# A change to a kernel

A Trainium2 kernel in raw Bass for eight cores. Each change is traced through the code before it is run; then its result is given, and at the end why.

## The inputs

From the reference program:

~~~python
kernel_name = 'mk_macaron_d1_jaxref_1024_4c98e2'
~~~

The reference program's inputs, by name, type and shape, before any split over the cores:

~~~text
L0_attn_x: float32 [8, 2048, 1024]
L0_attn_W_qkv: float32 [1024, 3072]
L0_attn_b_qkv: float32 [3072]
L0_attn_A_qkv: float32 [1024, 8]
L0_attn_B_qkv: float32 [8, 3072]
L0_attn_W_proj: float32 [1024, 1024]
L0_attn_b_proj: float32 [1024]
L0_attn_A_proj: float32 [1024, 8]
L0_attn_B_proj: float32 [8, 1024]
L0_ffn_cn_w1: float32 [1024, 1024]
L0_ffn_cn_b1: float32 [1024]
L0_ffn_cn_w2: float32 [1024, 512]
L0_ffn_cn_b2: float32 [512]
L0_ffn_cn_w3: float32 [512, 256]
L0_ffn_cn_b3: float32 [256]
L0_ffn_cn_w4: float32 [256, 1]
L0_ffn_cn_b4: float32 [1]
L0_ffn_gc_w1: float32 [1024, 512]
L0_ffn_gc_b1: float32 [512]
L0_ffn_gc_w2: float32 [512, 256]
L0_ffn_gc_b2: float32 [256]
L0_ffn_gc_w3: float32 [256, 1]
L0_ffn_gc_b3: float32 [1]
L0_ffn_adaptive_range: float32 [1]
~~~

## The kernel

This version passes the check below. Parts that the changes do not touch are left out, as marked.

~~~python
import numpy as np
import concourse.bass as bass
import concourse.mybir as mybir
from concourse.bass_utils import run_bass_kernel_spmd
F32 = mybir.dt.float32
BF16 = mybir.dt.bfloat16
I32 = mybir.dt.int32
AF = mybir.ActivationFunctionType
ALU = mybir.AluOpType
AX = mybir.AxisListType
SBUF_BASE = 16512
SBUF_END = 229376
N_CORES = 8
T = 2048
D = 1024
CH = 8
TL = 128
NT = 16
SL = 256
NSL = 8
QBL = 512
NQB = 4
KT = 16
H = 16
NPP = NQB * CH
TABLE_LN_EXP = 6
TABLE_GELU = 10
COL_B1, COL_A1, COL_GT, COL_T0, COL_GB3, COL_B4 = range(6)
RSQRT_SEED = 1597463007.0
class Sems:
    def __init__(self, nc):
        self.nc = nc
        self.by_name = {}
    def __call__(self, name):
        if name not in self.by_name:
            self.by_name[name] = self.nc.alloc_semaphore(name)
        return self.by_name[name]
def uv(s, *ps):
    return [("uv", s, p) for p in ps] if s < NSL else []
LAST = (NSL - 1, 2)
def net(s, c, fill=((), (), ())):
    return [("l2", s, c), *fill[0], ("l3", s, c), *fill[1], ("l4", s, c), *fill[2]]
def mid_order():
    yield from mid_head()
    for b in (0, 1):
        for i in range(8):
            yield "mv", b, i
            if b and i in (1, 5):
                yield ("selk" if i == 1 else "selq"), 0
    for b in (2, 3):
        yield "low", b
        for p in range(CH):
            yield "mk", b, p
            if b == 2 and p in (2, 6):
                yield ("selk" if p == 2 else "selq"), 1
        for p in range(CH):
            yield "mq", b, p
            if p == 3:
                yield "selk", b
        for i in range(8):
            yield "mv", b, i
            if i == 3:
                yield "selq", b
def mid_head():
    for b in (0, 1):
        yield "low", b
        for p in range(CH):
            yield "mk", b, p
    for b in (0, 1):
        for p in range(CH):
            yield "mq", b, p
OUT = {x: i for i, x in enumerate(x for x in mid_order() if x[0] in ("mk", "mq", "mv"))}
HEAD = list(mid_head())
TAIL = {8: (1, 1, 1, 1, 2, 2, 2, 2, 2), 9: (1, 1, 2, 2, 3, 8), 10: (1, 1, 1)}
def tail_fill(t):
    n = sum(sum(TAIL[u]) for u in TAIL if u < t)
    for k in TAIL[t]:
        yield HEAD[n:n + k]
        n += k
def tensor_turn(f, t):
    nets = [(t - 1 - c, c) for c in range(3) if 0 <= t - 1 - c < NSL]
    if LAST in nets:
        yield from [("th", 0), ("th", 1)]
    if f == "f1" and t in TAIL:
        gaps = list(tail_fill(t))
        for i, (s, c) in enumerate(nets):
            yield from net(s, c, gaps[3 * i:3 * i + 3])
        return
    fill = {0: (uv(t, 0), uv(t, 1), uv(t, 2)), 1: (uv(t, 3), uv(t, 4), []), 2: (uv(t, 5), uv(t, 6), uv(t, 7))}
    for s, c in nets:
        yield from net(s, c, fill[c])
def tensor_order(f):
    if f == "f1":
        yield from [("tp", 0), ("tp", 1), *uv(0, 0, 1, 2, 3, 4, 5, 6, 7), ("tp", 2), ("gs", 0), ("gs", 1), ("gs", 2),
                    ("tp", 3), *uv(1, 0, 1, 2, 3), ("gs", 3), ("tp", 4), *uv(1, 4, 5), ("gs", 4), ("tp", 5),
                    *uv(1, 6, 7), ("gs", 5)]
        yield from net(0, 0, (uv(2, 0), uv(2, 1), [("gs", 6), ("gs", 7), *uv(2, 2)]))
        yield from [*uv(2, 3, 4), ("gs", 8), ("gs", 9), *uv(2, 5)]
        yield from net(1, 0, (uv(2, 6), uv(2, 7), [("gs", 10), ("gs", 11)]))
        yield from [*(("gs", t) for t in range(12, 16)), ("gc",)]
        yield from net(2, 0, (uv(3, 0), uv(3, 1), uv(3, 2, 3)))
        yield from net(0, 1, (uv(3, 4), uv(3, 5), []))
        yield from net(1, 1, (uv(3, 6), uv(3, 7), []))
        yield from net(0, 2)
    else:
        yield from [*uv(0, 0, 1, 2, 3), ("gs", 11), ("proj", 24), ("proj", 25), *uv(0, 4), ("proj", 26), ("proj", 27),
                    *uv(0, 5), ("proj", 28), ("proj", 29), ("gs", 12), *uv(0, 6), ("proj", 30), ("proj", 31), ("gs", 13),
                    *uv(0, 7), *uv(1, 0, 1, 2), ("gs", 14), ("gs", 15)]
        yield from net(0, 0, (uv(1, 3), uv(1, 4), [("gc",)]))
        yield from [*uv(1, 5, 6, 7), *uv(2, 0, 1, 2)]
        yield from net(1, 0, (uv(2, 3), uv(2, 4), uv(2, 5)))
        yield from net(0, 1, (uv(2, 6), uv(2, 7), []))
        yield from tensor_turn(f, 3)
    for t in range(4, NSL + 3):
        yield from tensor_turn(f, t)
    if f == "f1":
        yield from list(mid_order())[len(HEAD):]
def scalar_turn(f, t):
    if f == "f2" and t == NSL + 3:
        yield from [("pc", NSL - 1, 0), ("pc", NSL - 1, 1)]
    gaps = [[]] * 9
    if f == "f1" and t in TAIL:
        gaps = [[]] * (9 - len(TAIL[t])) + list(tail_fill(t))
    for c in range(3):
        if 0 <= t - 1 - c < NSL:
            yield from net(t - 1 - c, c, gaps[3 * c:3 * c + 3])
        if c == 0:
            if 0 <= t - 3 < NSL:
                yield from [("g", t - 3, 2, 0), ("g", t - 3, 2, 1)]
            if (t - 3, 2) == LAST:
                yield from [("he", 0), ("he", 1)]
                if f == "f2":
                    yield from [("pc", NSL - 2, 0), ("pc", NSL - 2, 1)]
            if t < NSL:
                yield "g", t, 0, 0
        elif c == 1:
            if 0 <= t - 1 < NSL:
                yield from [("g", t - 1, 1, 0), ("g", t - 1, 1, 1)]
            if t < NSL:
                yield "g", t, 0, 1
        else:
            if t < NSL:
                yield from [("v", t, 0), ("v", t, 1)]
            if f == "f1" and 0 <= t - 4 < NSL:
                yield from [("n2ap", 2 * t - 8), ("n2ap", 2 * t - 7)]
def scalar_order(f):
    if f == "f1":
        yield from [("ap", 0), ("xe", 0), ("ap", 1), ("xe", 1), ("g", 0, 0, 0), ("g", 0, 0, 1), ("v", 0, 0), ("ap", 2),
                    ("ap", 3), ("v", 0, 1), ("xe", 2), ("xe", 3), ("ap", 4), ("ap", 5), ("g", 1, 0, 0), ("xe", 4),
                    ("g", 1, 0, 1), ("xe", 5), ("ap", 6), ("v", 1, 0), ("ap", 7), ("v", 1, 1), ("ap", 8)]
        yield from net(0, 0, ([("ap", 9)], [("ap", 10)], [("g", 2, 0, 0)]))
        yield from [("ap", 11), ("g", 2, 0, 1), ("v", 2, 0), ("ap", 12), ("ap", 13)]
        yield from net(1, 0, ([("ap", 14)], [("v", 2, 1)], [("ap", 15)]))
        yield "gc",
        yield from net(2, 0, ([("g", 0, 1, 0)], [("g", 0, 1, 1)], [("g", 1, 1, 0), ("g", 1, 1, 1), ("g", 3, 0, 0)]))
        yield from net(0, 1, ([], [("v", 3, 0)], [("g", 3, 0, 1)]))
        yield from net(1, 1, ([], [("v", 3, 1)], [("g", 0, 2, 0), ("g", 0, 2, 1)]))
        yield from [("g", 2, 1, 0), ("g", 2, 1, 1)]
        yield from net(0, 2)
    else:
        yield from [("g", 0, 0, 0), ("g", 0, 0, 1), ("v", 0, 0), ("ap3", 12), ("ap3", 13), ("v", 0, 1), ("ap3", 14),
                    ("ap3", 15), ("g", 1, 0, 0)]
        yield from net(0, 0)
        yield from [("gc",), ("g", 1, 0, 1), ("v", 1, 0), ("g", 0, 1, 0), ("g", 0, 1, 1), ("v", 1, 1)]
        yield from [*net(1, 0), ("g", 2, 0, 0)]
        yield from [*net(0, 1), ("g", 1, 1, 0), ("g", 1, 1, 1), ("g", 2, 0, 1), ("v", 2, 0), ("v", 2, 1)]
        yield from scalar_turn(f, 3)
    for t in range(4, NSL + 4):
        yield from scalar_turn(f, t)
    if f == "f1":
        yield from list(mid_order())[len(HEAD):]
def vector_turn(f, t):
    if t == NSL + 1:
        yield "w", NSL - 1
    if 0 <= t - 4 < NSL:
        yield "out", t - 4
    if f == "f1" and t == NSL:
        yield "tq",
    if t < NSL:
        yield "u", t, 0
    if 0 <= t - 1 < NSL:
        yield "z", t - 1, 1
    if f == "f1" and 0 <= t - 4 < NSL and t < NSL + 1:
        yield "n2st", t - 4
    if t < NSL:
        yield "u", t, 1
    if 0 <= t - 2 < NSL:
        yield "z", t - 2, 2
    if f == "f1" and 0 <= t - 4 < NSL and t >= NSL + 1:
        yield "n2st", t - 4
def vector_order(f):
    if f == "f1":
        yield from [("st", 0), ("st", 1), ("rs", 0), ("neg", 0), ("neg", 1), ("u", 0, 0), ("u", 0, 1), ("st", 2),
                    ("st", 3), ("rs", 1), ("st", 4), ("st", 5), ("rs", 2), ("u", 1, 0), ("u", 1, 1), ("st", 6),
                    ("st", 7), ("rs", 3), ("st", 8), ("st", 9), ("rs", 4), ("u", 2, 0), ("st", 10), ("st", 11),
                    ("rs", 5), ("u", 2, 1), ("st", 12), ("st", 13), ("rs", 6), ("st", 14), ("st", 15), ("rs", 7),
                    ("gm",), ("gc",), ("z", 0, 1), ("u", 3, 0), ("z", 1, 1), ("u", 3, 1), ("z", 0, 2), ("z", 2, 1), ("z", 1, 2)]
    else:
        yield from [("u", 0, 0), ("u", 0, 1), *(("proj", gi) for gi in range(24, 28)), ("rs3", 12),
                    *(("proj", gi) for gi in range(28, 32)), ("rs3", 14), ("u", 1, 0), ("gs", 11), ("gm",),
                    ("u", 1, 1), ("gc",), ("z", 0, 1), ("u", 2, 0),
                    ("z", 1, 1), ("u", 2, 1), ("z", 0, 2)]
        yield from vector_turn(f, 3)
    for t in range(4, NSL + 4):
        yield from vector_turn(f, t)
def sync_turn(f, t):
    if 0 <= t - 3 < NSL and (t - 3, 2) != LAST:
        yield from [("h", t - 3, 2, 0), ("h", t - 3, 2, 1)]
    if t < NSL:
        yield "h", t, 0, 0
    if 0 <= t - 1 < NSL:
        yield from [("h", t - 1, 1, 0), ("h", t - 1, 1, 1)]
    if t < NSL:
        yield "h", t, 0, 1
    if f == "f1" and 0 <= t - 4 < NSL:
        yield from [("n2x", 2 * t - 8), ("n2x", 2 * t - 7)]
def sync_order(f):
    if f == "f1":
        yield from [("h", 0, 0, 0), ("h", 0, 0, 1), ("h", 1, 0, 0), ("h", 1, 0, 1), ("xt", 6), ("xt", 7), ("xt", 8),
                    ("h", 2, 0, 0), ("xt", 9), ("h", 2, 0, 1), *(("xt", t) for t in range(10, 16)), ("h", 0, 1, 0),
                    ("h", 0, 1, 1), ("h", 1, 1, 0), ("h", 1, 1, 1), ("h", 3, 0, 0), ("h", 3, 0, 1), ("h", 0, 2, 0),
                    ("h", 0, 2, 1), ("h", 2, 1, 0), ("h", 2, 1, 1)]
    else:
        yield from [("h", 0, 0, 0), ("h", 0, 0, 1), ("x2", 12), ("x2", 13), ("x2", 14), ("x2", 15),
                    ("h", 1, 0, 0), ("h", 1, 0, 1)]
        yield from [("h", 0, 1, 0), ("h", 0, 1, 1), ("h", 2, 0, 0), ("h", 1, 1, 0), ("h", 1, 1, 1), ("h", 2, 0, 1)]
        yield from sync_turn(f, 3)
    for t in range(4, NSL + 4):
        yield from sync_turn(f, t)
def places(steps):
    return {x: i for i, x in enumerate(steps)}
ST = ("f1", "f2")
NET = {f: places(x[1:] for x in tensor_order(f) if x[0] == "l2") for f in ST}
ZED = {f: places(x[1:] for x in vector_order(f) if x[0] == "z") for f in ST}
IN_PLACE = (NSL - 2, 2)
IN_ZT = {f: [x for x in ZED[f] if x != IN_PLACE] for f in ST}
BEFORE = {f: {b: a for a, b in zip(IN_ZT[f], IN_ZT[f][1:])} for f in ST}
USE = {f: places((x[1], x[2] - 1) if x[0] == "z" else (x[1], 2) for x in vector_order(f) if x[0] in ("z", "out")) for f in ST}
GEL = {f: [{x[1:3]: n + 1 for n, x in enumerate(x for x in scalar_order(f) if x[0] == "g" and x[3] == i)}
           for i in range(2)] for f in ST}
NETS = {f: list(NET[f]) for f in ST}
def build_program():
    nc = bass.Bass("TRN2", target_bir_lowering=False)
    sem = Sems(nc)
    def din(name, shape):
        return nc.dram_tensor(name, list(shape), F32, kind="ExternalInput").ap()
    xs = din("xs", [NT, 2, 128, 512])
    pack = din("pack", [128, 19])
    b1r = din("b1r", [2, 128, 512])
    bpr = din("bpr", [2, 128, 512])
    Wqk = din("Wqk", [8, 4, 128, 512])
    Wva = din("Wva", [2, 8, 128, 512])
    Aqp = din("Aqp", [128, CH * 8])
    BBq = din("BBq", [128, D])
    Wpj = din("Wpj", [128, CH * D])
    ApT = din("ApT", [8, D])
    Bpj = din("Bpj", [8, D])
    cw1 = din("cw1", [2, 8, 128, 512])
    cw2 = din("cw2", [8, 128, 512])
    cw3 = din("cw3", [2, 128, 512])
    gw1 = din("gw1", [8, 128, 512])
    gw2 = din("gw2", [2, 128, 512])
    y = nc.dram_tensor("y", [NT, 2, 128, 512], F32, kind="ExternalOutput").ap()
    x1d = nc.dram_tensor("x1d", [NT, 2, 128, 512], F32, kind="Internal").ap()
    x2d = nc.dram_tensor("x2d", [NT, 2, 128, 512], F32, kind="Internal").ap()
    def rows(dram):
        return dram.rearrange("b p f -> p b f")
    def cut(sb):
        return sb.rearrange("p (b f) -> p b f", f=512)
    def at(name, shape, dtype, off):
        size = int(np.prod(shape[1:])) * mybir.dt.size(dtype)
        assert SBUF_BASE + off + size <= SBUF_END, (name, off, size)
        return nc.alloc_sbuf_tensor_at(name, list(shape), dtype, offset=SBUF_BASE + off)
    class Region:
        def __init__(self, start, end):
            self.off, self.end = start, end
        def new(self, name, shape, dtype):
            t = at(name, shape, dtype, self.off)
            self.off += (int(np.prod(shape[1:])) * mybir.dt.size(dtype) + 31) // 32 * 32
            assert self.off <= self.end, name
            return t
    KB1 = 1024
    rc = Region(0, 3392)
    cols = rc.new("cols", [128, 8], F32)
    cpool = rc.new("cpool", [128, 8], F32)
    ones_c = rc.new("ones_c", [128, 64], BF16)
    selq = rc.new("selq", [128, 128], BF16)
    biasP = rc.new("biasP", [128, H // 2], F32)
    sq32 = rc.new("sq32", [32, 32], F32)
    sq32b = rc.new("sq32b", [32, 32], F32)
    bmax = rc.new("bmax", [16, 8], F32)
    pk = rc.new("pk", [128, 19], F32)
    w4b = rc.new("w4b", [128, 2], BF16)
    gw3rep = rc.new("gw3rep", [128, 2 * 128], BF16)
    gcs = rc.new("gcs", [128, NT * CH], F32)
    gcsum = rc.new("gcsum", [128, CH], F32)
    gcbf = rc.new("gcbf", [128, CH], BF16)
    hg1 = rc.new("hg1bf", [128, 4], BF16)
    hg2 = rc.new("hg2bf", [128, 2], BF16)
    st6 = [rc.new("st6_%d" % i, [128, 12], F32) for i in range(2)]
    Aq_sb = rc.new("Aq_sb", [128, CH * 8], BF16)
    mv = rc.new("mv", [128, 2 * NT], F32)
    rs = rc.new("rs", [128, NT], F32)
    nmr = rc.new("nmr", [128, NT], F32)
    mv2 = rc.new("mv2", [128, 2 * NT], F32)
    rs2 = rc.new("rs2", [128, NT], F32)
    nmr2 = rc.new("nmr2", [128, NT], F32)
    nh = rc.new("nh", [128, 2], F32)
    nt1 = rc.new("nt1", [128, 2], F32)
    ny = rc.new("ny", [128, 2], F32)
    nv = rc.new("nv", [128, 2], F32)
    th = rc.new("th", [128, 8], F32)
    be = rc.new("be", [128, 8], F32)
    al = rc.new("al", [128, 8], F32)
    g1 = rc.new("g1", [128, 2], F32)
    c1 = rc.new("c1", [128, 2], F32)
    q1 = rc.new("q1", [128, 2], F32)
    q2 = rc.new("q2", [128, 2], F32)
    kA = rc.new("kA", [128, 2], F32)
    kH = rc.new("kH", [128, 2], F32)
    kB = rc.new("kB", [128, 2], F32)
    kN = rc.new("kN", [128, 2], F32)
    kP = rc.new("kP", [128, 2], F32)
    kM = rc.new("kM", [128, 2], F32)
    b2s, b3s, gb1s, gb2s, w4c, gw3c, ar, b4, gb3 = [
        pk[:, lo:hi] for lo, hi in ((0, 4), (4, 6), (6, 10), (10, 12), (12, 14), (14, 16), (16, 17), (17, 18), (18, 19))]
    def kb(name, shape, dtype, off):
        return at(name, shape, dtype, 3392 + int((off - 4) * KB1))
    XT = kb("XT", [128, NQB * CH * QBL], BF16, 4)
    WO = {"f1": (36, 44), "f2": (106, 114)}
    wcn1 = {f: [kb(f + "wcn1_%d" % h, [128, 4 * D], BF16, WO[f][h]) for h in range(2)] for f in ST}
    wneg = {f: kb(f + "wneg", [128, 4 * D], BF16, 52) for f in ST}
    wcn2 = kb("wcn2", [128, CH * 512], BF16, 60)
    wcn3 = kb("wcn3", [128, 4 * 256], BF16, 68)
    B1O = {"f1": 70, "f2": 134}
    B1 = {f: kb(f + "B1", [128, D], F32, B1O[f]) for f in ST}
    UVO = {"f1": (74, 90, 106, 122), "f2": (138, 154, 74, 170)}
    UV = {f: [kb(f + "uv%d" % i, [128, 4 * D], F32, UVO[f][i]) for i in range(4)] for f in ST}
    ZO = {"f1": 138, "f2": 186}
    zt = {f: [kb(f + "zt%d" % i, [128, D], F32, ZO[f] + 4 * i) for i in range(2)] for f in ST}
    HO = {"f1": 146, "f2": 122}
    hb = {f: [kb(f + "hb%d" % i, [128, D], BF16, HO[f] + 2 * i) for i in range(4)] for f in ST}
    HTO = {"f1": 154, "f2": 36}
    hT = {f: [kb(f + "hT%d" % i, [128, CH * SL], BF16, HTO[f] + 4 * i) for i in range(4)] for f in ST}
    XLO = {"f1": (170, 174, 178, 182), "f2": (194, 198, 90, 94)}
    xl = {f: [kb(f + "xl%d" % i, [128, D], F32, XLO[f][i]) for i in range(4)] for f in ST}
    OTO = {"f1": 186, "f2": 98}
    ot = {f: [kb(f + "ot%d" % i, [128, D], F32, OTO[f] + 4 * i) for i in range(2)] for f in ST}
    H2O = {"f1": 200, "f2": 202}
    h2b = {f: [kb(f + "h2b%d" % i, [128, 4 * SL], BF16, H2O[f] + 2 * i) for i in range(2)] for f in ST}
    H3O = {"f1": 204, "f2": 130}
    h3b = {f: [kb(f + "h3b%d" % i, [128, 2 * SL], BF16, H3O[f] + i) for i in range(2)] for f in ST}
    GWO = {"f1": (122, 130), "f2": (170, 178)}
    wgc1 = {f: kb(f + "wgc1", [128, CH * 512], BF16, GWO[f][0]) for f in ST}
    wgc2 = {f: kb(f + "wgc2", [128, 4 * 256], BF16, GWO[f][1]) for f in ST}
    xlp = xl["f1"] + ot["f1"] + zt["f1"]
    xn = [kb("xn%d" % i, [128, D], BF16, 194 + 2 * i) for i in range(3)]
    xnp = xn + [kb("xnp%d" % i, [128, D], BF16, 132 + 2 * i) for i in range(3)] + [
        kb("xnq%d" % i, [128, D], BF16, 162 + 2 * i) for i in range(4)]
    NXP = len(xnp)
    ident = kb("ident", [128, 128], BF16, 208)
    Wk = kb("Wk", [128, CH * D], BF16, 74)
    Wq = kb("Wq", [128, CH * D], BF16, 90)
    Wv = kb("Wv", [128, CH * D], BF16, 122)
    KB = [kb("K%d" % b, [128, CH * QBL], BF16, o) for b, o in enumerate((36, 44, 170, 186))]
    QB = [kb("Q%d" % b, [128, CH * QBL], BF16, o) for b, o in enumerate((106, 114, 178, 194))]
    vals = kb("vals", [128, KT * D], BF16, 138)
    tq = [kb("tq%d" % i, [128, QBL], BF16, 52 + i) for i in range(2)]
    sqs = [kb("sqs0", [128, 4 * QBL], BF16, 202), kb("sqs1", [128, 4 * QBL], BF16, 70)]
    Ball = kb("Ball", [128, D], BF16, 206)
    ones_f = kb("ones_f", [1, 128], F32, 56)
    wpf = kb("wpf", [128, CH * D], F32, 4)
    Wp = kb("Wp", [128, CH * D], BF16, 74)
    PT = [kb("PT%d" % i, [128, 2 * QBL], BF16, 122 + 2 * i) for i in range(4)]
    rec = [kb("rec%d" % i, [128, QBL], F32, 202 + 2 * i) for i in range(2)]
    ApT_sb = kb("ApT_sb", [8, D], BF16, 70)
    Bp_sb = kb("Bp_sb", [8, D], BF16, 72)
    BP = kb("BP", [128, D], F32, 130)
    xr = [kb("xr%d" % i, [128, D], F32, o) for i, o in enumerate((90, 94, 102, 44, 48))]
    xn3 = [kb("xn3_%d" % i, [128, D], BF16, 98 + 2 * i) for i in range(2)]
    PS = nc.alloc_psum_tensor("PS", [128, 4096], F32)
    consts = (1e-5, 0.125, 2.0, 0.5, 1.0 / D, -0.5)
    for i, cv in enumerate(consts):
        nc.const_aps.register(F32, cv, cpool[:, i:i + 1])
    def col(i):
        return cols[:, i:i + 1]
    def w1_at(kc, m):
        return (m // 2) * 2048 + kc * 256 + (m % 2) * 128
    def xt_tile(t):
        b, o = t // 4, (t % 4) * TL
        return XT[:, b * 4096:(b + 1) * 4096].rearrange("p (c t) -> p c t", c=CH)[:, :, o:o + TL]
    def xt_chunk(t, kc):
        o = (t // 4) * 4096 + kc * QBL + (t % 4) * TL
        return XT[:, o:o + TL]
    def pairs(buf, s):
        return buf[:, 2 * s:2 * s + 2]
    def one(buf, t):
        return buf[:, t:t + 1]
    LNO = {"f1": 1, "n2": 2, "f2": 3}
    NTP = 6
    LOADS_B1 = {"f1": 1, "f2": 2}
    def wait_xt(eng, t, stage):
        if stage == "f1" and t < NTP:
            eng.wait_ge(sem("xe"), t + 1)
        else:
            eng.wait_ge(sem("xT%d" % t), 16 * (LNO[stage] - (t < NTP)))
    def load_global_weights(eng, f):
        eng.dma_start(cut(wgc1[f][:]), rows(gw1)).then_inc(sem(f + "gw"), 16)
        eng.dma_start(cut(wgc2[f][:]), rows(gw2)).then_inc(sem(f + "gw"), 16)
    FFN_GW = 16 * 2
    L2B = (2048, 2560)
    L3B, STB = 3072, 3584
    GCB = STB + 128
    L4B = L3B
    TPB = (2048, 1024)
    HPB = 2048
    def v_weights(f, kc, h):
        j = (kc + 4) % 8
        if 2 <= j < 6:
            return wneg[f][:, h * 2048 + (j - 2) * 512:h * 2048 + (j - 1) * 512]
        return wcn1[f][h][:, j * 512:(j + 1) * 512]
    def pe_ffn(pe, f):
        for what, *of in tensor_order(f):
            if what == "tp":
                t, = of
                pe.wait_ge(sem("f1ap"), t + 1)
                if t == 0:
                    pe.wait_ge(sem("ident"), 1)
                if t >= 2:
                    pe.wait_ge(sem("xe"), t)
                for c in range(CH):
                    o = TPB[t == 1] + c * TL
                    mm = pe.matmul(PS[0:128, o:o + TL], xnp[t % NXP][:, c * 128:(c + 1) * 128], ident[:],
                                   start=True, stop=True)
                mm.then_inc(sem("tp"), 1)
            elif what == "gs":
                t, = of
                if f == "f1":
                    pe.wait_ge(sem("f1ap"), t + 1)
                    pe_gs(pe, xnp[t % NXP], STB + t * CH)
                else:
                    pe.wait_ge(sem("f2ap"), t + 1)
                    if t == 11:
                        pe.wait_ge(sem("t_norm"), NPP)
                    pe_gs(pe, xn3[t % 2], STB + t * CH)
            elif what == "proj":
                gi, = of
                if gi == 24:
                    pe.wait_ge(sem("t_norm"), NPP)
                if gi >= 26:
                    pe.wait_ge(sem("p_ev"), gi - 1)
                pe_proj(pe, gi, L2B[gi % 2])
            elif what == "uv":
                s, p = of
                q, h = divmod(p, 2)
                i, w = q % 2, q // 2
                o = 1024 * (q % 2) + 512 * h
                if s == 0 and q == 0:
                    pe.wait_ge(sem(f + "w1_%d" % h), 16)
                    if f == "f2" and h == 0:
                        pe.wait_ge(sem("t_exp"), NPP * KT)
                if s == 0 and w == 1:
                    pe.wait_ge(sem(f + "neg"), h + 1)
                if h == 0 and w == 0:
                    wait_xt(pe, 2 * s + i, f)
                    if s:
                        pe.wait_ge(sem(f + "ve"), 2 * s - 1 + i)
                if h == 0 and w == 1:
                    pe.wait_ge(sem(f + "ue"), 2 * s + i + 1)
                for kc in range(CH):
                    rhs = v_weights(f, kc, h) if w else wcn1[f][h][:, kc * 512:(kc + 1) * 512]
                    mm = pe.matmul(PS[0:128, o:o + 512], xt_chunk(2 * s + i, kc), rhs,
                                   start=(kc == 0), stop=(kc == CH - 1))
                if h == 1:
                    mm.then_inc(sem(f + "uv"), 1)
            elif what == "th":
                i, = of
                k = NET[f][LAST]
                pe.wait_ge(sem(f + "h%d" % i), GEL[f][i][LAST])
                pe.wait_ge(sem(f + "h2"), 4 * k)
                pe.wait_ge(sem(f + "th"), k)
                for c in range(CH):
                    o = HPB + D * i + c * TL
                    mm = pe.matmul(PS[0:128, o:o + TL], hb[f][2 * (k % 2) + i][:, c * 128:(c + 1) * 128], ident[:],
                                   start=True, stop=True)
                mm.then_inc(sem("hp"), 1)
            elif what == "l2":
                s, c = of
                k = NET[f][s, c]
                if k == 0:
                    if f == "f1":
                        pe.wait_ge(sem("w23"), 32)
                        pe.wait_ge(sem("xe"), NTP)
                    else:
                        pe.wait_ge(sem("p_ev"), NPP)
                if (s, c) == LAST:
                    pe.wait_ge(sem("he"), 2 * ST.index(f) + 2)
                for i in range(2):
                    if (s, c) != LAST:
                        pe.wait_ge(sem(f + "hT%d%d" % (k % 4, i)), 16 * (k // 4 + 1))
                for m in range(4):
                    o = L2B[m // 2] + (m % 2) * SL
                    if k and m % 2 == 0:
                        pe.wait_ge(sem(f + "h2"), 4 * (k - 1) + m + 2)
                    for kc in range(CH):
                        mm = pe.matmul(PS[0:128, o:o + SL], wcn2[:, kc * 512 + m * 128:kc * 512 + (m + 1) * 128],
                                       hT[f][k % 4][:, kc * SL:(kc + 1) * SL], start=(kc == 0), stop=(kc == CH - 1))
                    if m % 2 == 1:
                        mm.then_inc(sem(f + "l2"), 1)
            elif what == "l3":
                k = NET[f][tuple(of)]
                pe.wait_ge(sem(f + "h2"), 4 * (k + 1))
                if k:
                    pe.wait_ge(sem(f + "th"), k)
                for m in range(2):
                    for kc in range(4):
                        mm = pe.matmul(PS[0:128, L3B + m * SL:L3B + (m + 1) * SL],
                                       wcn3[:, kc * 256 + m * 128:kc * 256 + (m + 1) * 128],
                                       h2b[f][k % 2][:, kc * SL:(kc + 1) * SL], start=(kc == 0), stop=(kc == 3))
                mm.then_inc(sem(f + "l3"), 1)
            elif what == "l4":
                k = NET[f][tuple(of)]
                pe.wait_ge(sem(f + "h3"), 2 * (k + 1))
                if k == 0:
                    pe.wait_ge(sem("consts"), 2)
                for i in range(2):
                    for kc in range(2):
                        mm = pe.matmul(PS[0:128, L4B + i:L4B + i + 1], h3b[f][k % 2][:, kc * SL + i * TL:kc * SL + (i + 1) * TL],
                                       w4b[:, kc:kc + 1], start=(kc == 0), stop=(kc == 1))
                mm.then_inc(sem(f + "l4"), 1)
            elif what in ("low", "mk", "mq", "mv", "selk", "selq"):
                pe_mid(pe, what, *of)
            else:
                pe.wait_ge(sem(f + "gc"), 1)
                pe.wait_ge(sem(f + "gw"), FFN_GW)
                for mg in range(4):
                    for kc in range(CH):
                        mm = pe.matmul(PS[0:128, GCB + mg:GCB + mg + 1],
                                       wgc1[f][:, kc * 512 + mg * 128:kc * 512 + (mg + 1) * 128],
                                       gcbf[:, kc:kc + 1], start=(kc == 0), stop=(kc == CH - 1))
                mm.then_inc(sem(f + "g_pe"), 1)
                pe.wait_ge(sem(f + "g_act"), 4)
                for mg in range(2):
                    for kc in range(4):
                        mm = pe.matmul(PS[0:128, GCB + 4 + mg:GCB + 5 + mg],
                                       wgc2[f][:, kc * 256 + mg * 128:kc * 256 + (mg + 1) * 128],
                                       hg1[:, kc:kc + 1], start=(kc == 0), stop=(kc == 3))
                mm.then_inc(sem(f + "g_pe"), 1)
                pe.wait_ge(sem(f + "g_act"), 6)
                for kc in range(2):
                    mm = pe.matmul(PS[0:128, GCB + 6:GCB + 7], gw3rep[:, kc * 128:(kc + 1) * 128], hg2[:, kc:kc + 1],
                                   start=(kc == 0), stop=(kc == 1))
                mm.then_inc(sem(f + "g_pe"), 1)
    def pe_gs(pe, src, o):
        for c in range(CH):
            mm = pe.matmul(PS[0:128, o + c:o + c + 1], src[:, c * 128:(c + 1) * 128], ones_c[:, 0:1],
                           start=True, stop=True)
        mm.then_inc(sem("gs"), 1)
    def act_ffn(act, f):
        if f == "f1":
            act.wait_ge(sem("pk"), 16)
        load_table(act, TABLE_GELU)
        for what, *of in scalar_order(f):
            if what == "ap":
                t, = of
                act.wait_ge(sem("f1rs"), t // 2 + 1)
                if t >= NXP:
                    wait_xt(act, t - NXP, "f1")
                    act.wait_ge(sem("gs"), t - NXP + 1)
                act.activation(xnp[t % NXP][:], xlp[t % 8][:], AF.Identity, bias=one(nmr, t), scale=one(rs, t)
                               ).then_inc(sem("f1ap"), 1)
            elif what == "he":
                i, = of
                k = NET[f][LAST]
                act.wait_ge(sem("hp"), 2 * ST.index(f) + i + 1)
                act.wait_ge(sem(f + "l2"), 2 * (k - 3))
                out = hT[f][k % 4][:].rearrange("p (c t) -> p c t", c=CH)[:, :, i * TL:(i + 1) * TL]
                act.activation(out, PS[0:128, HPB + D * i:HPB + D * (i + 1)].rearrange("p (c t) -> p c t", c=CH), AF.Copy
                               ).then_inc(sem("he"), 1)
            elif what == "pc":
                s, i = of
                t = 2 * s + i
                act.wait_ge(sem("kc"), s - NSL + 3)
                act.wait_ge(sem(f + "xl%d" % (t % 4)), 16 * (t // 4 + 1))
                act.wait_ge(sem(f + "out"), t - 1)
                for to, of_, b, m in TWIST:
                    last = act.activation(ot[f][i][:, to:to + 256], xl[f][t % 4][:, of_:of_ + 256], AF.Identity,
                                          bias=one(m, i), scale=one(b, i))
                last.then_inc(sem("pc"), 1)
            elif what == "ap3":
                t, = of
                act.wait_ge(sem("n2rs"), NSL + t // 2 - 5)
                act.wait_ge(sem("gs"), NT + t - 1)
                wait_xt(act, t - 2, "f2")
                act.activation(xn3[t % 2][:], xr[slot(t)][:], AF.Identity, bias=one(nmr, t), scale=one(rs, t)
                               ).then_inc(sem("f2ap"), 1)
            elif what == "xe":
                t, = of
                act.wait_ge(sem("tp"), t + 1)
                act.activation(xt_tile(t), PS[0:128, TPB[t == 1]:TPB[t == 1] + D].rearrange("p (c t) -> p c t", c=CH), AF.Copy
                               ).then_inc(sem("xe"), 1)
            elif what == "n2ap":
                t, = of
                act.wait_ge(sem("n2rs"), t // 2 + 1)
                if t >= 3:
                    wait_xt(act, t - 3, "n2")
                else:
                    act.wait_ge(sem("gs"), NT)
                    wait_xt(act, NT - 1, "f1")
                act.activation(xn[t % 3][:], xl["f1"][t % 4][:], AF.Identity, bias=one(nmr2, t), scale=one(rs2, t)
                               ).then_inc(sem("n2ap"), 1)
            elif what == "v":
                s, i = of
                act.wait_ge(sem(f + "uv"), 4 * s + 2 + i + 1)
                if s >= 4:
                    act.wait_ge(sem(f + "z"), 2 * ZED[f][s - 4, 2] + 2)
                if s == 3:
                    act.wait_ge(sem(f + "g_pe"), 3)
                    if f == "f1":
                        for t in range(NT - 3, NT):
                            wait_xt(act, t, "f1")
                act.activation(UV[f][s % 4][:, (2 + i) * D:(3 + i) * D], PS[0:128, 1024 * i:1024 * (i + 1)], AF.Copy
                               ).then_inc(sem(f + "ve"), 1)
            elif what == "g":
                s, c, i = of
                k = NET[f][s, c]
                if c == 0:
                    act.wait_ge(sem(f + "ue"), 2 * s + i + 1)
                    src = UV[f][s % 4][:, i * D:(i + 1) * D]
                else:
                    j = ZED[f][s, c]
                    act.wait_ge(sem(f + "z"), 2 * j + i + 1)
                    src = UV[f][s % 4][:, (2 + i) * D:(3 + i) * D] if (s, c) == IN_PLACE else zt[f][i][:]
                if k >= 2:
                    act.wait_ge(sem(f + "hT%d%d" % ((k - 2) % 4, i)), 16 * ((k - 2) // 4 + 1))
                act.activation(hb[f][2 * (k % 2) + i][:], src, AF.Gelu).then_inc(sem(f + "h%d" % i), 1)
            elif what == "l2":
                k = NET[f][tuple(of)]
                if k >= 2:
                    act.wait_ge(sem(f + "l3"), k - 1)
                for m in range(4):
                    act.wait_ge(sem(f + "l2"), 2 * k + m // 2 + 1)
                    o = L2B[m // 2] + (m % 2) * SL
                    act.activation(h2b[f][k % 2][:, m * SL:(m + 1) * SL], PS[0:128, o:o + SL], AF.Gelu,
                                   bias=b2s[:, m:m + 1]).then_inc(sem(f + "h2"), 1)
            elif what == "l3":
                k = NET[f][tuple(of)]
                act.wait_ge(sem(f + "l3"), k + 1)
                if k >= 2:
                    act.wait_ge(sem(f + "l4"), k - 1)
                for m in range(2):
                    act.activation(h3b[f][k % 2][:, m * SL:(m + 1) * SL], PS[0:128, L3B + m * SL:L3B + (m + 1) * SL],
                                   AF.Gelu, bias=b3s[:, m:m + 1]).then_inc(sem(f + "h3"), 1)
            elif what == "l4":
                k = NET[f][tuple(of)]
                act.wait_ge(sem(f + "l4"), k + 1)
                if k >= 4:
                    act.wait_ge(sem(f + "cc"), USE[f][NETS[f][k - 4]] + 1)
                act.activation(th[:, 2 * (k % 4):2 * (k % 4) + 2], PS[0:128, L4B:L4B + 2], AF.Tanh, bias=col(COL_B4),
                               scale=0.5).then_inc(sem(f + "th"), 1)
            elif what in ("low", "mk", "mq", "mv", "selk", "selq"):
                act_mid(act, what, *of)
            else:
                act.wait_ge(sem(f + "g_pe"), 1)
                for mg in range(4):
                    act.activation(hg1[:, mg:mg + 1], PS[0:128, GCB + mg:GCB + mg + 1], AF.Gelu,
                                   bias=gb1s[:, mg:mg + 1]).then_inc(sem(f + "g_act"), 1)
                act.wait_ge(sem(f + "g_pe"), 2)
                for mg in range(2):
                    act.activation(hg2[:, mg:mg + 1], PS[0:128, GCB + 4 + mg:GCB + 5 + mg], AF.Gelu,
                                   bias=gb2s[:, mg:mg + 1]).then_inc(sem(f + "g_act"), 1)
                act.wait_ge(sem(f + "g_pe"), 3)
                act.activation(col(COL_GT), PS[0:128, GCB + 6:GCB + 7], AF.Tanh, bias=col(COL_GB3), scale=0.5
                               ).then_inc(sem(f + "g_act"), 1)
    def dve_stats(dve, src, mean_var, t):
        st = st6[t % 2]
        for h in range(2):
            dve.bn_stats(st[:, 6 * h:6 * h + 6], src[:, 512 * h:512 * h + 512])
        dve.drain()
        dve.bn_aggr(mean_var[:, 2 * t:2 * t + 2], st[:, 0:12])
# ... lines 681 to 710 left out
    def dve_coupling(dve, f, k, out):
        dve.wait_ge(sem(f + "th"), k + 1)
        dve.drain()
        return dve.tensor_scalar(out, th[:, 2 * (k % 4):2 * (k % 4) + 2], col(COL_B1), col(COL_A1), ALU.mult, ALU.add)
    TWIST = ((0, 512, kB, kP), (256, 768, kN, kM), (512, 0, kN, kM), (768, 256, kB, kP))
    def dve_ffn(dve, f):
# ... lines 717 to 724 left out
        for what, *of in vector_order(f):
# ... lines 726 to 738 left out
            elif what == "gs":
                t, = of
                dve.wait_ge(sem("gs"), 2 * NT)
                dve.tensor_copy(gcs[:, t * CH:NT * CH], PS[0:128, STB + t * CH:STB + NT * CH])
            elif what == "proj":
                gi, = of
# ... lines 745 to 749 left out
            elif what == "u":
                s, i = of
                dve.wait_ge(sem(f + "uv"), 4 * s + i + 1)
                if s == 0:
                    dve.wait_ge(sem(f + "B1"), 16 * LOADS_B1[f])
# ... lines 755 to 757 left out
            elif what == "gm":
                src = gcs[:]
                if f == "f1":
                    dve.wait_ge(sem("gs"), NT)
                    src = PS[0:128, STB:STB + NT * CH]
                dve.drain()
                dve.reduce_sum(gcsum[:], src.rearrange("p (t c) -> p c t", t=NT), axis=AX.X)
# ... lines 765 to 772 left out
            elif what == "z":
# ... lines 774 to 777 left out
                U = [UV[f][s % 4][:, i * D:(i + 1) * D] for i in range(2)]
                V = [UV[f][s % 4][:, (2 + i) * D:(3 + i) * D] for i in range(2)]
# ... lines 780 to 812 left out
            elif what == "w":
                s, = of
                bes = pairs(be, s % 4)
                for i in range(2):
                    U, V = [UV[f][s % 4][:, n * D:(n + 1) * D] for n in (i, 2 + i)]
# ... lines 818 to 867 left out
    def dve_neg(dve, f, q):
        dve.wait_ge(sem(f + "w1_%d" % q), 16)
        dve.tensor_scalar_mul(wneg[f][:, q * 2048:(q + 1) * 2048], wcn1[f][q][:, 1024:3072], -1.0
                              ).then_inc(sem(f + "neg"), 1)
# ... lines 872 to 915 left out
    def store_x(pool, f, t):
        dst = x1d if f == "f1" else y
        pool.wait_ge(sem(f + "out"), t + 1)
        pool.dma_start(rows(dst[t]), cut(xl[f][t % 4][:])).then_inc(sem(f + "st%d" % (t % 4)), 16)
    LOWB, KSB, QSB = 3584, 2048, 2560
    BD_PROD, BD_NORM, BD_ROW, BD_BC, BD_BIAS = range(1, 6)
    def group(p):
        return 32 * (p % 4)
    def pe_mid(pe, what, b, *of):
# ... lines 925 to 937 left out
        elif what in ("mk", "mq"):
# ... lines 939 to 952 left out
            pe.matmul(PS[0:128, o:o + QBL], Ball[g:g + 9, c:c + 128], tq[b % 2][g:g + 9, :],
                      start=False, stop=True, tile_position=(g, 0)).then_inc(sem("o_mm"), 1)
        elif what == "mv":
            i, = of
# ... lines 957 to 965 left out
            pe.matmul(PS[0:128, o:o + 512], tq[b % 2][g:g + 9, kt * 128:(kt + 1) * 128], Ball[g:g + 9, 512:1024],
                      start=False, stop=True, tile_position=(g, 0)).then_inc(sem("o_mm"), 1)
        else:
            w = 0 if what == "selk" else 1
# ... lines 970 to 980 left out
    def pe_bound(pe):
        pe.wait_ge(sem("bound"), BD_ROW)
        pe.matmul(PS[0:128, LOWB:LOWB + H // 2], ones_f[:], sq32b[0:1, 16:16 + H // 2], start=True, stop=True
                  ).then_inc(sem("bound"), 1)
    def act_mid(act, what, b, *of):
# ... lines 986 to 992 left out
        elif what in ("mk", "mq", "mv"):
# ... lines 994 to 1019 left out
    def dve_squares(dve, b, w):
        what, src = ("mq", QB[b]) if w else ("mk", KB[b])
        for h in range(2):
            i = 4 * b + 2 * w + h
            dve.wait_ge(sem("ev"), OUT[what, b, 4 * h + 3] + 1)
            if i >= 2:
                dve.wait_ge(sem("sel"), i - 1)
            part = src[:, h * 4 * QBL:(h + 1) * 4 * QBL]
            dve.tensor_tensor(sqs[h][:], part, part, ALU.mult).then_inc(sem("sqd"), 1)
    def dve_bmax(dve, b, w):
        bank = QSB if w else KSB
        dve.wait_ge(sem("sel"), 4 * b + 2 * w + 2)
        dve.reduce_max(bmax[0:16, 4 * w + b:4 * w + b + 1], PS[0:16, bank:bank + QBL], axis=AX.X
                       ).then_inc(sem("bmx"), 1)
# ... lines 1034 to 1055 left out
    TASK = 10
    PARTS = {8: (0, 1, 2, 3), 12: (4, 5, 6, 7)}
    PARTS_LAST = {4: (0, 1, 2, 3), 8: (4, 5, 6, 7)}
    def slot(t):
        return t % 3 if t < 14 else t - 11
    def parts(pp):
        return PARTS_LAST if pp == NPP - 1 else PARTS
    def pv_bank(pp):
        return 2048 + 1024 * (pp % 2)
    def free_bank(pp):
        return pv_bank(pp + 1)
    def gs_of(pp):
        return (pp - 11) // 2 if pp >= 11 and pp % 2 == 1 else None
    def pe_merge(pe, kc):
        for half in range(2):
            o = free_bank(kc) + 512 * half
            pe.wait_ge(sem("ap"), 32)
            pe.matmul(PS[0:128, o:o + 512], ApT_sb[0:8, kc * 128:(kc + 1) * 128],
                      Bp_sb[0:8, half * 512:(half + 1) * 512], start=True, stop=True).then_inc(sem("wb_mm"), 1)
    def dve_merge(dve, kc):
        dve.wait_ge(sem("wpf%d" % (kc // 2)), 16)
        for half in range(2):
            o = free_bank(kc) + 512 * half
            to = kc * D + half * 512
            dve.wait_ge(sem("wb_mm"), 2 * kc + half + 1)
            dve.scalar_tensor_tensor(Wp[:, to:to + 512], PS[0:128, o:o + 512], 2.0, wpf[:, to:to + 512],
                                     ALU.mult, ALU.add).then_inc(sem("wb"), 1)
    def pe_proj(pe, gi, o, parts=range(CH)):
        t, half = divmod(gi, 2)
        qb, tt = divmod(t, 4)
        for kc in parts:
            mm = pe.matmul(PS[0:128, o:o + 512], QB[qb][:, kc * QBL + tt * TL:kc * QBL + (tt + 1) * TL],
                           Wp[:, kc * D + half * 512:kc * D + (half + 1) * 512], start=(kc == 0), stop=(kc == CH - 1))
        if kc == CH - 1:
            mm.then_inc(sem("p_mm"), 1)
# ... lines 1091 to 1110 left out
    def pe_attn(pe):
        pe.wait_ge(sem("ev"), 24 * NQB)
        pe.wait_ge(sem("bound"), BD_BIAS)
        for g in range(NPP * KT + 2):
            if g >= 2:
                pe.wait_ge(sem("t_exp"), g - 1)
            if g < NPP * KT:
# ... lines 1118 to 1120 left out
                for h in range(2):
                    ko = p * QBL + (kt % 4) * 128
                    mm = pe.matmul(PS[0:128, s0 + 512 * h:s0 + 512 * h + QBL],
                                   KB[kt // 4][64 * h:64 * h + 64, ko:ko + 128],
                                   QB[qb][64 * h:64 * h + 64, p * QBL:(p + 1) * QBL],
                                   start=True, stop=True, tile_position=(64 * h, 0))
                mm.then_inc(sem("t_st"), 1)
            if g < 2:
# ... lines 1129 to 1166 left out
    def act_attn(act):
        act.wait_ge(sem("bound"), BD_BIAS)
        for g in range(NPP * KT):
            pp = g // KT
            p = pp % CH
            s0 = 1024 * (g % 2)
            act.wait_ge(sem("t_st"), g + 1)
            act.activation(PT[g % 4][:], PS[0:128, s0:s0 + 1024], AF.Exp, bias=biasP[:, p:p + 1], scale=0.125
                           ).then_inc(sem("t_exp"), 1)
# ... lines 1176 to 1205 left out
    def load_x1(sp, t):
        if t < 3:
            sp.wait_ge(sem("wb"), 2 * CH)
        elif t < 14:
            sp.wait_ge(sem("x2st%d" % ((t - 3) % 2)), 16 * ((t - 3) // 2 + 1))
        else:
            sp.wait_ge(sem("t_st"), (NPP - 1) * KT + 8)
        sp.wait_ge(sem("f1st%d" % (t % 4)), 16 * (t // 4 + 1))
        sp.dma_start(cut(xr[slot(t)][:]), rows(x1d[t])).then_inc(sem("xr%d" % slot(t)), 16)
    def sp_x2(sp, t):
        sp.wait_ge(sem("f2ap"), t + 1)
        sp.dma_start_transpose(xt_tile(t), xn3[t % 2][:]).then_inc(sem("xT%d" % t), 16)
        sp.dma_start(rows(x2d[t]), cut(xr[slot(t)][:])).then_inc(sem("x2st%d" % (t % 2)), 16)
    def pool_bias(pool, t):
        pool.wait_ge(sem("xr%d" % slot(t)), 16 * (t // 3 + 1 if t < 14 else 1))
        if t == 0:
            pool.wait_ge(sem("f2B1"), 32)
        pool.tensor_tensor(xr[slot(t)][:], xr[slot(t)][:], BP[:], ALU.add).then_inc(sem("xb"), 1)
    def load_xp(pool, t):
        if t >= 8:
            pool.wait_ge(sem("f1ap"), t - 7)
        pool.dma_start(cut(xlp[t % 8][:]), rows(xs[t])).then_inc(sem("xp%d" % (t % 8)), 16)
    def load_qk(pool, dst, q0, q, when):
        pool.wait_ge(sem("f1l2"), 2 * (NET["f1"][when] + 1))
        pool.dma_start(cut(dst[:, q * 2048:(q + 1) * 2048]), rows(Wqk[q0 + q])).then_inc(sem("wqk_%d" % q), 16)
    def load_table(act, i):
        act.add_instruction(mybir.InstLoadActFuncSet(
            name=nc.get_next_instruction_name(), act_func_set_id=i, ins=[], outs=[]))
    with nc.Block() as block:
# ... lines 1235 to 1244 left out
            sp.dma_start(cut(B1["f2"][:]), rows(b1r)).then_inc(sem("f2B1"), 16)
# ... lines 1246 to 1256 left out
        def _(pool):
# ... lines 1258 to 1263 left out
            for t in range(2, 6):
                load_xp(pool, t)
            pool.dma_start(cut(wcn2[:]), rows(cw2)).then_inc(sem("w23"), 16)
            pool.dma_start(cut(wcn3[:]), rows(cw3)).then_inc(sem("w23"), 16)
            load_xp(pool, 6)
# ... lines 1269 to 1292 left out
                    pool.wait_ge(sem("he"), 2)
# ... lines 1294 to 1306 left out
                pool.dma_start(cut(wcn1["f2"][h][:]), rows(cw1[h])).then_inc(sem("f2w1_%d" % h), 16)
# ... lines 1308 to 1341 left out
        def _(act):
            act.wait_ge(sem("consts"), 1)
            act_ffn(act, "f1")
            act_attn(act)
            act_ffn(act, "f2")
        @block.tensor
        def _(pe):
            pe.wait_ge(sem("consts"), 1)
            pe_ffn(pe, "f1")
            pe_bound(pe)
            pe_attn(pe)
            pe_ffn(pe, "f2")
    return nc
_CACHE = {}
def _get_program():
    if not _CACHE:
        _CACHE["nc"] = build_program()
    return _CACHE["nc"]
def kernel(**inputs):
    def of(name):
        return np.asarray(inputs["L0_" + name], dtype=np.float32)
    def by_rows(w):
        return w.reshape(-1, 128, w.shape[1]).transpose(1, 0, 2).reshape(128, -1)
    def by_parts(w, n):
        return np.stack([by_rows(part) for part in np.split(w, n, axis=1)])
    def columns(v):
        return v.reshape(-1, 128).T
    def rows(v):
        return np.repeat(v[None], 128, axis=0)
    def blocks(a):
        return a.reshape(a.shape[:-1] + (-1, 512)).swapaxes(-3, -2)
    def low_rank(Bm, bias):
        rows9 = np.concatenate([Bm, bias[None]])
        q, k, v = (rows9[:, i * D:(i + 1) * D] for i in range(3))
        out = np.zeros((128, D), np.float32)
        for g in range(4):
            at = [w[:, 128 * p:128 * (p + 1)] for w in (k, q) for p in (g, g + 4)] + [v[:, 512 * (g % 2):512 * (g % 2 + 1)]]
            out[32 * g:32 * g + 9] = np.concatenate(at, axis=1)
        return out
# ... lines 1381 to 1405 left out
~~~

## The check

Each version is built for the chip and then run in the instruction-level simulator with its race detector on. The run must end, and the outputs must be finite and agree with the reference within bounds. A version can fail by a data race, a semaphore race, a deadlock, NaN or inf, wrong values, a read of memory that it has not written, or a refusal by the build. The simulator fills memory that was never written with NaN and refuses most reads of bytes that still belong to an earlier tile.

## Change 1, to the kernel above

~~~diff
--- before.py
+++ after.py
@@ -81,6 +81,12 @@
     nets = [(t - 1 - c, c) for c in range(3) if 0 <= t - 1 - c < NSL]
     if LAST in nets:
         yield from [("th", 0), ("th", 1)]
+    if f == "f2" and t >= NSL:
+        if t > NSL:
+            yield "warm", 8
+        for s, c in nets:
+            yield from net(s, c, ([("warm", 4)], [("warm", 4)], []))
+        return
     if f == "f1" and t in TAIL:
         gaps = list(tail_fill(t))
         for i, (s, c) in enumerate(nets):
@@ -107,7 +113,7 @@
                     *uv(0, 5), ("proj", 28), ("proj", 29), ("gs", 12), *uv(0, 6), ("proj", 30), ("proj", 31), ("gs", 13),
                     *uv(0, 7), *uv(1, 0, 1, 2), ("gs", 14), ("gs", 15)]
         yield from net(0, 0, (uv(1, 3), uv(1, 4), [("gc",)]))
-        yield from [*uv(1, 5, 6, 7), *uv(2, 0, 1, 2)]
+        yield from [*uv(1, 5, 6, 7), *uv(2, 0, 1, 2), ("warm", 12)]
         yield from net(1, 0, (uv(2, 3), uv(2, 4), uv(2, 5)))
         yield from net(0, 1, (uv(2, 6), uv(2, 7), []))
         yield from tensor_turn(f, 3)
@@ -473,6 +479,10 @@
                                    start=(kc == 0), stop=(kc == CH - 1))
                 if h == 1:
                     mm.then_inc(sem(f + "uv"), 1)
+            elif what == "warm":
+                n, = of
+                for _ in range(n):
+                    pe.matmul(PS[0:128, STB:STB + 512], wcn2[:, 0:128], wcn2[:, 0:512], start=True, stop=True)
             elif what == "th":
                 i, = of
                 k = NET[f][LAST]
~~~

### Trace

1. Hunks in order.
 - `tensor_turn`: for `f == "f2"` and t >= 8, it yields `("warm", 8)` if t > 8, then nets with `("warm", 4)` in two gaps, then returns. This stands after the `LAST in nets` test.
 - `tensor_order`, f2: `("warm", 12)` after `uv(2, 0, 1, 2)`.
 - `pe_ffn`: a `warm` branch of n matmuls writing `PS[0:128, STB:STB + 512]` from `wcn2`, with no wait and no increment.

2. Operands. STB is 3584, so each warm writes fp32 columns 3584 to 4095: 2048 bytes, exactly bank 7, within the 512-column limit. The stationary operand is 128 by 128 and the moving one 128 by 512, both BF16. `wcn2` holds 8*512 = 4096 columns, waited for in f1 with `pe.wait_ge(sem("w23"), 32)`. It occupies 60 to 68 KB; the printed later buffers nearest to it are `ones_f` at 56 and `ApT_sb` and `sqs1` at 70, so the bytes remain valid. Legal.

3. Does the early return lose work? At t = 8, 9, 10 `uv(t, ...)` gives an empty list because s >= NSL, so the old fills were empty. The nets remain: t=8 (7,0),(6,1),(5,2); t=9 (7,1),(6,2); t=10 (7,2). `NET` counts only `l2`, so its indices and every semaphore count are unchanged. Closed.

4. Who else touches bank 7 in f2? The `gs` columns STB + 8t up to 3711; the gate at GCB = 3712 to 3718; and `th`, whose `o = HPB + D * i + c * TL` starts at 2048. UV uses banks 0-3, L2B banks 4 and 5, and L3B/L4B bank 6.

5. First place, `("warm", 12)`. Could it hit ACT's read of `GCB + 6` or DVE's copy of `gcs`?
 - PE runs `gc` inside net(0,0), then uv(1,5..7) and uv(2,0..2). For uv(2,2), q=1, h=0, i=1, w=0, so PE waits `f2ve >= 2*2-1+1 = 4`.
 - ACT's order is `("gc",)`, g(1,0,1), v(1,0), two g, v(1,1); v(1,1) is the fourth `ve`. The Trainium skill states that ScalarE's queue is strict FIFO, so the gate tanh precedes that increment.
 - DVE's `tensor_copy(gcs...)` stands ahead of `gm` and `gc` in `vector_order`, and PE's `gc` waits `f2gc`. The incrementing line is among the omitted ones, but the gate chain depends on its result.
 - The printed chain orders this placement.

6. t=8. The warm sits between l2, l3 and l4 of (7,0), (6,1), (5,2). No printed f2 step reads bank 7 after the gate and before `he`. At t=9 `("warm", 8)` comes first, then the nets; again no reader. PE's own writes follow one another in order, and `start=True, stop=True` leaves no open accumulation group in bank 7. Nothing there.

7. t=10. `LAST` is (7,2) and nets = [(7,2)], so the yield order is ("th",0), ("th",1), ("warm",8), l2(7,2), warm 4, l3, warm 4, l4.
 - For i=1, `th` writes from 2048 + 1024 = 3072 to 4095: c = 0..3 fill bank 6 and c = 4..7 fill 3584 to 4095, bank 7. Then `mm.then_inc(sem("hp"), 1)`.
 - ACT's `he` 1 waits `hp >= 2*1+1+1 = 4` and reads `PS[0:128, HPB + D * i:HPB + D * (i + 1)]`, that is 3072 to 4095, into hT.

8. Is anything placed between the warm writes and that read? The PE wait `pe.wait_ge(sem("he"), 2 * ST.index(f) + 2)`, value 4, belongs to `l2` of LAST, which comes after the eight warm matmuls. The warm branch has no wait. PE therefore issues eight whole-bank writes straight after the matmul whose increment releases ACT. Nothing orders these writes with the ACT read: same bank, same partitions, same columns. The Trainium skill states that TensorE writing a bank and quadrant while ScalarE reads it is a collision.

9. Timing does not rescue it: ACT cannot start `he` 1 before `hp` reaches 4, and does `he` 0 first, while PE proceeds at once. The transposed half of slice 7 (c = 4..7) is also open to being replaced by finite products of `wcn2`. Wrong values would follow, but the unordered access comes first.

10. Weighing: the first placement and t=8, t=9 hold. At t=10 the warm writes and `he` 1 touch bank 7 unordered on every schedule, so the race detector should report a data race between PE and ACT. Corrupt values are only its consequence.

Verdict before the run: it fails with a data race (chance of passing: 3 in 100).

### Result

The version failed with a data race.

~~~text
PsumBankConflict: PSUM bank conflict (core 0): Activation READ(PS) and the earlier PE WRITE(PS) both use PSUM bank 7, partitions 0-31, and nothing orders them: the earlier instruction is PE instruction #7885 and engine Activation is only synchronized with PE instructions through #7877.
Prior Instruction I-15592 :  PE Matmult out=[dt.float32@PS_set+3584:[[4096, 128], [1, 512]]] in=[dt.bfloat16@wcn2_92_set:[[4096, 128], [1, 512]], dt.bfloat16@wcn2_92_set:[[4096, 128], [1, 128]]] start_tensor_calc=True stop_tensor_calc=True tile_size=(128, 128) tile_position=(0, 0) 
Current Instruction I-6213 : ACT Activation out=[dt.bfloat16@f2hT3_123_set+128:[[2048, 128], [256, 8], [1, 128]]] in=[dt.float32@PS_set+3072:[[4096, 128], [1, 1024]], 0, 1, 0] func=ActivationFunctionType.Copy  update:S[he]++1
~~~

## Trying a fix

Steps 7 to 9 found this: PE #7877 fits the last transpose of `("th", 1)`, and #7885 the eighth matmul of `("warm", 8)`, both on bank 7, which ACT's `he` 1 reads from 3072. Those eight writes must come before the transposes.

~~~diff
--- before.py
+++ after.py
@@ -80,9 +80,9 @@
 def tensor_turn(f, t):
     nets = [(t - 1 - c, c) for c in range(3) if 0 <= t - 1 - c < NSL]
+    if f == "f2" and t > NSL:
+        yield "warm", 8
     if LAST in nets:
         yield from [("th", 0), ("th", 1)]
     if f == "f2" and t >= NSL:
-        if t > NSL:
-            yield "warm", 8
         for s, c in nets:
             yield from net(s, c, ([("warm", 4)], [("warm", 4)], []))
~~~

At t = 10 the eight warm matmuls now precede `th`, so the `hp` increment also covers them before `he` 1 reads. The two groups of four follow the wait for `he` at 4. Counts and the t = 9 order stay the same. The run reached #7885 without reporting an earlier placement. The remaining risk is an omitted line that uses bank 7 late, which seems small. Chance of passing: 95 in 100.

The patched version passed the check.

The run confirms that the patched order passes the check; the patched version was not run on a chip. The patch cures the fault and keeps all the warm matmuls. It gives up the filler between the transposes and the wait for `he`, and puts eight matmuls ahead of `th`. "Those eight writes must come before the transposes" is too strong: after that wait in `l2` of LAST they would be ordered too.

## Why change 1 failed

The deciding rule comes from the message and the Trainium skill's PSUM page: accesses by two engines to one bank and quadrant need an order. Before the change PE went from `("th", 1)` straight to `l2` of LAST, where the wait for `he` stands ahead of its first matmul. A chip could be harmed: if the two accesses meet, that page gives a `PSUM_COLLISION` error with wrong reads.

The trace in hindsight. The forecast was right, for the right cause. Steps 7 and 8 decided it, and both hold. One side claim in step 2 is false: "the printed later buffers nearest to it are `ones_f` at 56"; `wneg["f2"]` starts at 52 and is 8 KB, so it ends at 60, touching `wcn2`. There is still no overlap. Step 9 also overstates the part at risk: chunks c = 4..7 of i = 1 are half of one 128-row tile, which is a quarter of slice 7 and not half.

Step 5 leaned on an omitted `f2gc` increment. The patched version keeps `("warm", 12)` where it was and passes, which supports the step. The wrong values of step 9 were not observed: the run stopped at the bank conflict, and in the patched version those eight matmuls come before the transposes that overwrite their columns.

To carry over. When filler matmuls are added to a PE order, check every place the generator emits them against each read or write of that bank by another engine, above all between a matmul whose increment releases a reader and the PE wait for that reader.
